# A change to a kernel

A Trainium2 kernel in raw Bass. Each change is traced through the code before it is run; then its result is given, and at the end why.

## The inputs

From the reference program:

~~~python
kernel_name = 'mk_gnn_resnorm_d4_gnn_r8_227f29'
~~~

The reference program's inputs, by name, type and shape:

~~~text
x: float32 [12500, 64]
src: int32 [400000]
dst: int32 [400000]
edge_attr_32: float32 [400000, 32]
edge_attr_64: float32 [400000, 64]
L2_gnn_W1: float32 [64, 64]
L2_gnn_b1: float32 [64]
L2_gnn_W2: float32 [64, 64]
L2_gnn_b2: float32 [64]
L3_gnn_WQ: float32 [64, 64]
L3_gnn_bQ: float32 [64]
L3_gnn_WK: float32 [64, 64]
L3_gnn_bK: float32 [64]
L3_gnn_WV: float32 [64, 64]
L3_gnn_bV: float32 [64]
L3_gnn_WO: float32 [64, 64]
L3_gnn_bO: float32 [64]
L3_gnn_We1: float32 [32, 32]
L3_gnn_be1: float32 [32]
L3_gnn_We2: float32 [32, 8]
L3_gnn_be2: float32 [8]
~~~

## The kernel

This version passes the check below. Parts that the changes do not touch are left out, as marked.

~~~python
import concourse.bass as bass
from concourse import mybir
from contextlib import ExitStack
P = 128
def ring(eng, count, step):
    with eng.Fori(0, count // 2) as g:
        step(2 * g, 0, g)
        step(2 * g + 1, 1, g)
    if count % 2:
        step(count - 1, 0, count // 2)
def chunks(eng, count, step):
    with eng.Fori(0, count) as c:
        step(c)
def in_turn(eng, count, groups, group, start, mid, late, late_at=1):
    def chunk(c, before):
        for q in range(groups):
            group(c, q)
            if before is not None and q == 0:
                mid(before)
            if before is not None and q == late_at:
                late(before)
        start(c)
    chunk(0, None)
    with eng.Fori(0, count - 1) as c:
        chunk(c + 1, c)
    mid(count - 1)
    late(count - 1)
def nothing(*_):
    pass
class Chain:
    def __init__(self, eng, sem, base=0):
        self.eng, self.sem, self.base, self.n = eng, sem, base, 0
    def __call__(self, ins):
        self.n += 1
        ins.then_inc(self.sem, 1)
        self.eng.wait_ge(self.sem, self.base + self.n)
def build_gnn(nc, x, src, dst, ea32, ea64, W1, b1, W2, b2, WQ, bQ, WK, bK, WV, bV, WO, bO,
              We1, be1, We2, be2, out):
    F32, I32, BF16, I16 = mybir.dt.float32, mybir.dt.int32, mybir.dt.bfloat16, mybir.dt.int16
    ALU, ACT, AX = mybir.AluOpType, mybir.ActivationFunctionType, mybir.AxisListType
    N, F = x.shape
    E = src.shape[0]
    D32 = ea32.shape[1]
    H = be2.shape[0]
    DK = F // H
    EP = E // P
    T = 125
    NB = EP // T
    TS = 25
    NS = T // TS
    NT = -(-N // P)
    NPAD = NT * P
    LAST = N - (NT - 1) * P
    CT = 14
    NC = NT // CT
    DB = 625
    NR = E // DB
    SC = 7
    W = F
    HB = 2 * NT // 2
    WB = 4
    NBH = P // 2 // WB
    GH = 7
    GC = NT // GH
    GB = 4
    QB = [GB] * (CT // GB) + [CT % GB]
    NQ = len(QB)
    MS = 4
    G4 = P // D32
    MG = 16
    NG = -(-T // MG)
    JB = MG // G4
    HT = CT // 2
    W3 = F + 2 * H
    A3 = F + H
    BIG = 1.5e38
    LOW = 1.0e30
    EPS = 1e-5
    nc_ctx = ExitStack()
    with nc_ctx as ctx:
        def dram(name, shape, dt=F32):
            return nc.dram_tensor(name, shape, dt).ap()
        def sem(name):
            return ctx.enter_context(nc.semaphore(name))
# ... lines 85 to 98 left out
        def keep(name, shape, dt=F32):
            return ctx.enter_context(nc.sbuf_tensor(name, shape, dt))
        inside = keep("inside", [P, EP], BF16)
        ident = keep("ident", [P, P])
# ... lines 103 to 138 left out
        fold = keep("fold", [P, F])
# ... lines 140 to 150 left out
        AR = nc.sbuf_bytes_remaining // 4 // 16 * 16 - 64
        arena = keep("arena", [P, AR])
        used = [0]
        def lay(shape, dt=F32, at=None):
            n = 1
            for s in shape[1:]:
                n *= s
            if at is not None:
                used[0] = at
            o = used[0]
            used[0] += -(-n // 16) * 16
            assert used[0] <= AR, (used[0], AR)
            v = arena[:, o:o + n]
            if dt is not F32:
                v = v.bitcast(dt)
            if len(shape) == 2:
                return v
            names = "abcd"[:len(shape) - 1]
            return v.rearrange("p (%s) -> p %s" % (" ".join(names), " ".join(names)),
                               **dict(zip(names, shape[1:])))
# ... lines 171 to 201 left out
        zc = lay([P, CT, F], at=AR - CT * F * 5 - 16)
        zT = lay([P, HT * P])
        kv_o = lay([P, CT, 2 * F])
        q_o = lay([P, CT, F])
        got64 = arena[:, node_end:node_end + NT * F].rearrange("p (a b) -> p a b", a=NT)
        rows12 = lay([P, 2, T, F], at=node_end)
        parts = lay([P, NT, 3 * F // 2], at=node_end + NT * F).bitcast(BF16)
        adj_i = lay([P, MS, GB, GH * P // 2]).bitcast(BF16)
        sum_a = lay([P, GB * P])
        sum_b = lay([P, GB * P])
        assert used[0] <= AR - CT * F * 5 - 16
        kv = lay([P, NS, TS, 2 * F], at=0)
        qf = lay([P, T, F])
        acc = lay([P, T + 1, W3])
        prod = lay([P, TS, F])
        score = lay([P, TS, H])
        arg = lay([P, 2, TS, H])
        keepf = lay([P, T, H])
        bias_i = lay([P, 2, T, H])
        ea_in = lay([P, T * D32])
        ea_T = lay([P, JB * P])
        mlp_h = lay([P, JB * P])
        seam_m = lay([P, 8, P], at=0)
        psum = ctx.enter_context(nc.psum_tensor("psum", [P, 8, 512], F32))
        bank = [psum[:, i, :] for i in range(8)]
        s_ident = sem("s_ident")
        s_iota = sem("s_iota")
        s_zeroed = sem("s_zeroed")
        s_dst = sem("s_dst")
        s_samp = sem("s_samp")
        s_wt = sem("s_wt")
        s_wt_cp = sem("s_wt_cp")
        s_wt_T = sem("s_wt_T")
        s_ends = sem("s_ends")
        s_ends_bc = sem("s_ends_bc")
        s_samp_f = sem("s_samp_f")
        s_samp_bc = sem("s_samp_bc")
        s_chain = sem("s_chain")
        s_setup_done = sem("s_setup_done")
        s_level1 = sem("s_level1")
        s_found = [sem(f"s_found{i}") for i in range(2)]
# ... lines 243 to 260 left out
            def __init__(self, name):
                self.t = sem(f"{name}_seam_transposed")
                self.scan = sem(f"{name}_seam_scanned")
                self.back = sem(f"{name}_seam_back")
                self.row = sem(f"{name}_seam_row")
                self.sum = sem(f"{name}_seam_sum")
                self.put = sem(f"{name}_seam_put")
        edge_seam = Seam("edge")
        gathered = [[sem(f"edge_gathered{j}{i}") for i in range(2)] for j in range(2)]
        class EdgePass:
            def __init__(self, i, name, table, scan, maximum, rows):
                self.i, self.table, self.scan, self.maximum, self.rows = i, table, scan, maximum, rows
                self.v = [i * ((NB + 1) // 2), i * (NB // 2)]
                self.gathered = gathered[i // 2]
                self.g0 = [v * T * 16 for v in ((NB + 1) // 2, NB // 2)] if i % 2 else [0, 0]
                self.mask0 = NB * (i + 1) if i else 0
                self.carry0 = i * (NB + 1) + 1
# ... lines 278 to 280 left out
        node_ztc = sem("node_zt_copied")
# ... lines 282 to 284 left out
        class NodeStage:
            def __init__(self, chain0, norm0, rows0, z0, mm0, got, got0):
                self.norm0, self.rows0, self.z0, self.mm0 = norm0 * NC, rows0 * NC, z0 * NC, mm0 * NC
                self.chain0 = chain0 * NC
                self.got = got_sems[got]
                self.got0 = [got0 * ((NC + 1) // 2), got0 * (NC // 2)]
# ... lines 291 to 296 left out
        n2 = NodeStage(23, 2, 2, 0, 0, "layer", 1)
        n3 = NodeStage(27, 2, 3, 1, 1, "layer", 2)
        n4 = NodeStage(40, 3, 4, 3, 2, "n4", 0)
        ea_seam, a_seam = Seam("ea"), Seam("att")
# ... lines 301 to 313 left out
        s_win = sem("s_win")
        s_win_idx = sem("s_win_idx")
        s_flag_in = sem("s_flag_in")
        s_flag_T = sem("s_flag_T")
        s_flag = sem("s_flag")
        b_pair = sem("b_pair")
        b_turned = sem("b_turned")
        b_keys = sem("b_keys")
        b_hot = sem("b_hot")
        b_count = sem("b_count")
        b_out = sem("b_out")
        b_stored = [sem(f"b_stored{i}") for i in range(2)]
        m_split = sem("m_split")
        m_used = sem("m_used")
        m_loaded = [sem(f"m_loaded{i}") for i in range(MS)]
        m_done = sem("m_done")
        m_copied = sem("m_copied")
        m_folded = sem("m_folded")
        m_got = sem("m_got")
        x_loaded = sem("x_loaded")
        x_pad = sem("x_pad")
        x3_loaded = sem("x3_loaded")
        x3_stored = sem("x3_stored")
        qkv_mm = sem("qkv_mm")
        qkv_copied = sem("qkv_copied")
        q_tab = sem("q_tab")
        q_scat = sem("q_scat")
        q_free = sem("q_free")
        q_first = sem("q_first")
        q_first_put = sem("q_first_put")
        a_idx = [sem(f"a_idx{i}") for i in range(2)]
# ... lines 345 to 364 left out
        s_slow = sem("s_slow")
        begun = sem("begun")
        src_v = src.rearrange("(p t) -> p t", p=P)
        dst_v = dst.rearrange("(p t) -> p t", p=P)
# ... lines 369 to 372 left out
        def scan_v(s):
            return s.rearrange("(p t) f -> p (t f)", p=P)
        def tiles(t):
            return t.rearrange("(t p) f -> p t f", p=P)
        def flat(v):
            return v.rearrange("p a b -> p (a b)")
        def over(v, n):
            a = v.shape[1]
            return v.rearrange("p (a o) -> p a o", o=1).to_broadcast([v.shape[0], a, n])
        def chunk(v, c):
            return v[:, bass.ds(c * CT, CT), :]
# ... lines 384 to 386 left out
        def _(sp):
# ... lines 388 to 411 left out
            def edge_pass(p, layer0=False):
# ... lines 413 to 418 left out
                def step(k, b, n, more=2):
                    sp.wait_ge(p.gathered[b], (n + 1) * (16 * T) + p.g0[b])
                    if more > 1:
                        sp.dma_start(idx_st[:, b, :], src_v[:, bass.ds((k + 2) * T, T)]).then_inc(e_idx[b], 16)
                    if layer0:
                        sp.wait_ge(ea_scanned, k + 1)
                        sp.dma_start(scan_v(scan_ea)[:, bass.ds(k * (T * F), T * F)], flat(eat)).then_inc(ea_stored, 16)
                        sp.dma_start(q_edge_v[:, bass.ds(k * (T * F), T * F)].rearrange("p (a b) -> p a b", a=5),
                                     zeros_z.rearrange("p (o b) -> p o b", o=1).to_broadcast([P, 5, T * F // 5])).then_inc(s_zero_edge, 16)
                        if more > 0:
                            sp.wait_ge(ea_stored, (k + 1) * 16)
                            sp.wait_ge(ea_carry, k + 2)
                            sp.dma_start(flat(eat), ea64_v[:, bass.ds((k + 1) * (T * F), T * F)]).then_inc(ea_loaded, 16)
                    sp.wait_ge(e_scanned[b], n + (p.v[b] + 1))
                    sp.dma_start(scan_v(p.scan)[:, bass.ds(k * (T * F), T * F)], flat(p.rows[:, b])).then_inc(e_stored[b], 16)
                    sp.wait_ge(e_stored[b], (n + (p.v[b] + 1)) * 16)
                    sp.sem_inc(e_free[b], 1)
# ... lines 436 to 445 left out
                sp.sem_inc(e_all_stored, 1)
            def product_loads(layer, late):
                def group(c, q):
                    nb = QB[q]
                    for k in range(GC):
                        i = (q * GC + k) % MS
                        h, g = divmod(k, GC // 2)
                        sp.wait_ge(m_used, c * (NQ * GC) + (layer * NC * NQ * GC + q * GC + k + 1))
                        sp.dma_start(adj_i[:, i, 0:nb, :],
                                     adj[h][bass.ds(c * CT + q * GB, nb), :, g * GH:(g + 1) * GH, :]
                                     .rearrange("b p h d -> p b (h d)")).then_inc(m_loaded[i], 16)
                in_turn(sp, NC, NQ, group, nothing, nothing, late, NQ - 2)
            def layer(i, p, store, late):
                with sp.If(fast == 1):
                    product_loads(i, late)
                with sp.Else():
                    edge_pass(p)
                    chunks(sp, NC, store)
            def store_rows(s, table, rows):
                def step(c):
                    sp.wait_ge(node_rows, c + (s.rows0 + 1))
                    sp.dma_start(chunk(tiles(table), c), chunk(rows, c)).then_inc(e_table, 16)
                return step
# ... lines 469 to 477 left out
            def tables(c):
                sp.wait_ge(node_rows, c + (n3.rows0 + 1))
                sp.dma_start(chunk(tiles(tab_x3), c), chunk(xcur, c)).then_inc(x3_stored, 16)
                sp.wait_ge(qkv_copied, (c + 1) * HT)
                sp.dma_start(chunk(tiles(tab_kv), c), kv_o).then_inc(q_tab, 16)
                sp.dma_start(chunk(tiles(tab_q), c), q_o).then_inc(q_tab, 16)
# ... lines 484 to 529 left out
        def _(pool):
            def gather(dst_ap, table, idx):
                return pool.indirect_dma_start(dst_ap, None, table, bass.IndirectOffsetOnAxis(ap=idx, axis=0))
            def scatter(table, idx, src_ap):
                return pool.indirect_dma_start(table, bass.IndirectOffsetOnAxis(ap=idx, axis=0), src_ap, None)
            pool.memset(ident[:, :], 0.0).then_inc(s_ident, 1)
            pool.iota(node_id[:, :], [[P, NT]], base=0, channel_multiplier=1, allow_small_or_imprecise_dtypes=True).then_inc(s_iota, 1)
            pool.iota(small[:, 0:1], [[0, 1]], base=0, channel_multiplier=1, allow_small_or_imprecise_dtypes=True).then_inc(s_iota, 1)
# ... lines 538 to 541 left out
            def edge_block(p, k, b, n):
                pool.wait_ge(e_idx[b], (n + (p.v[b] + 1)) * 16)
                pool.wait_ge(e_free[b], n + (p.v[b] + p.i + 1))
                pool.wait_ge(e_carry, k + p.carry0)
                pool.sem_inc(begun, 1)
                for t in range(T):
                    gather(p.rows[:, b, t, :], p.table, idx_st[:, b, t:t + 1]).then_inc(p.gathered[b], 16)
            def edge_pass(p):
                ring(pool, NB, lambda k, b, n: edge_block(p, k, b, n))
            def seam_fix(scan, sm, i=1, width=F):
                gather(seam_row[:, 0:W3 if width == A3 else F], scan, seam_idx[:, :]).then_inc(sm.row, 16)
                pool.wait_ge(sm.sum, i)
                scatter(scan, seam_idx[:, :], seam_row[:, 0:W3 if width == A3 else F]).then_inc(sm.put, 16)
                pool.wait_ge(sm.put, 16 * i)
            def fetch_nodes(sems, visits, pieces):
                per = 16 * CT * len(pieces)
                for c in range(NC):
                    if c >= 2:
                        pool.wait_ge(sems[c % 2], per * (c // 2 + visits[c % 2]))
                    for t in range(c * CT, (c + 1) * CT):
                        for rows, scan in pieces:
                            gather(rows[:, t, :], scan, end_idx[:, t:t + 1]).then_inc(sems[c % 2], 16)
# ... lines 564 to 586 left out
            def layer(s, p, scan):
                with pool.If(fast == 0):
                    pool.wait_ge(e_table, p.i * 16 * NC)
                    edge_pass(p)
                    pool.wait_ge(e_all_stored, p.i + 1)
                    seam_fix(scan, edge_seam, p.i + 1)
                    fetch_nodes(s.got, s.got0, [(got64, scan)])
# ... lines 594 to 599 left out
            for c in range(NC):
                pool.wait_ge(qkv_copied, HT * (c + 1))
                for t in range(CT):
                    scatter(q_edge, q_idx[:, c * CT + t:c * CT + t + 1], q_o[:, t, :]).then_inc(q_scat, 16)
# ... lines 604 to 609 left out
            def att(k, b, n):
                pool.wait_ge(a_idx[b], (n + 1) * 16)
                for u in range(NS):
                    pool.wait_ge(a_free[u], k + 1)
                    pool.sem_inc(begun, 1)
                    for t in range(TS):
                        i = u * TS + t
                        gather(kv[:, u, t, :], tab_kv, idx_st[:, b, i:i + 1]).then_inc(a_kv[u], 16)
# ... lines 618 to 622 left out
        def _(act):
            for i, w in enumerate((w1_bd, w2_bd)):
                act.wait_ge(s_wt_T, i + 1)
                act.activation(w[:, :], bank[i][:, 0:P], ACT.Copy).then_inc(s_wt_cp, 1)
            act.wait_ge(s_samp, 16)
            act.activation(samp_f[0:1, :], samp_i[0:1, :], ACT.Copy).then_inc(s_samp_f, 1)
            act.wait_ge(s_samp_bc, 1)
            act.activation(samp_bc[:, 0:512], bank[2][:, :], ACT.Copy).then_inc(s_samp_f, 1)
            act.activation(samp_bc[:, 512:NR], bank[3][:, 0:NR - 512], ACT.Copy).then_inc(s_samp_f, 1)
            def mlp(k, b, groups):
                for q in groups:
                    act.wait_ge(mlp_T, k * NG + (q + 1))
                    act.activation(ea_T, bank[0], ACT.Copy).then_inc(mlp_Tc, 1)
                    act.wait_ge(mlp_z, k * NG + (q + 1))
                    act.activation(mlp_h, bank[1], ACT.Silu, bias=be1_col[:, :]).then_inc(mlp_a, 1)
                    t0 = min(q * MG, T - MG)
                    act.wait_ge(mlp_b, k * NG + (q + 1))
                    act.activation(flat(bias_i[:, b, t0:t0 + MG, :]), bank[2][:, 0:MG * H], ACT.Copy).then_inc(mlp_bc, 1)
            def conv(c, b, n):
                act.wait_ge(s_found[b], (n + 1) * (16 * SC))
                act.wait_ge(s_found_used[b], n + 1)
                act.activation(flat(found_f[:, b]), flat(found[:, b]), ACT.Copy).then_inc(s_found_f[b], 1)
            ring(act, NT // SC, conv)
            act.wait_ge(s_sqrt, 1)
            act.activation(dis[:, :], deg1[:, :], ACT.Sqrt).then_inc(s_sqrt, 1)
            def pair(j):
                act.wait_ge(b_turned, j + 1)
                act.activation(keys, psum[:, 6, 0:2 * P].rearrange("p (a b) -> p a b", a=2), ACT.Copy).then_inc(b_keys, 1)
                for h in range(2):
                    act.wait_ge(b_stored[h], j * 32 + 32)
                    act.sem_inc(begun, 1)
                    with act.Fori(0, NBH // 2) as q:
                        for i in range(2):
# ... lines 656 to 658 left out
                            act.activation(o[:, :, :, bass.ds((2 * q + i) * WB, WB)],
                                           psum[:, 2 * i:2 * i + 2, 0:WB * NT].rearrange("p a (w h) -> p a h w", w=WB),
                                           ACT.Copy).then_inc(b_out, 1)
                    act.wait_ge(b_out, j * (2 * NBH) + ((h + 1) * NBH + 2))
                    for i, a in enumerate(adj):
                        act.dma_start(a[bass.ds(2 * j + h, 1), :, :, :].rearrange("b p h d -> p (b h d)"),
                                      flat(adj_o[:, h, i * (NT // 2):(i + 1) * (NT // 2), :])).then_inc(b_stored[h], 16)
            act.sem_inc(b_out, 2)
            for h in range(2):
                act.sem_inc(b_stored[h], 32)
            chunks(act, NT // 2, pair)
            act.wait_ge(s_flag, 1)
            fast = act.value_load(flag[0:1, 0:1], min_val=0, max_val=1)
            def copy_sums(layer):
                def group(c, q):
                    act.wait_ge(m_done, c * NQ + (layer * NC * NQ + q + 1))
                    for k, v in enumerate((sum_a, sum_b)):
                        for j in range(QB[q] // 2):
                            w = slice(j * 2 * P, (j + 1) * 2 * P)
                            i = act.activation(v[:, w].rearrange("p (a h w) -> p h a w", a=2, h=2),
                                               bank[k][:, w].rearrange("p (h a w) -> p h a w", a=2, h=2), ACT.Copy)
                    i.then_inc(m_copied, 1)
                return group
            def std(s, c):
                act.wait_ge(node_var, c + (s.norm0 + 1))
                act.activation(st[:, 2, :], st[:, 1, :], ACT.Sqrt).then_inc(node_std, 1)
            def copies(s, z):
                act.wait_ge(node_zt, z + s.z0)
                act.activation(zT[:, 0:4 * P], bank[3][:, :], ACT.Copy).then_inc(node_ztc, 1)
                act.activation(zT[:, 4 * P:HT * P], bank[4][:, 0:(HT - 4) * P], ACT.Copy).then_inc(node_ztc, 1)
            def stage3_mid(c):
                copies(n3, 2 * c + 1)
                std(n3, c)
            def stage3_late(c):
                copies(n3, 2 * c + 2)
                act.wait_ge(q_tab, c * 32 + 32)
                act.wait_ge(q_free, c + 1)
                for j in range(HT):
                    act.wait_ge(qkv_mm, c * HT + (j + 1))
                    v = bank[5 + j % 3][:, 0:6 * F].rearrange("p (a b) -> p a b", a=2)
                    act.activation(kv_o[:, 2 * j:2 * j + 2, :], v[:, :, F:3 * F], ACT.Copy)
                    act.activation(q_o[:, 2 * j:2 * j + 2, :], v[:, :, 0:F], ACT.Copy,
                                   scale=float(DK) ** -0.5).then_inc(qkv_copied, 1)
            def layer(i, start, mid=nothing, late=nothing):
                with act.If(fast == 1):
                    in_turn(act, NC, NQ, copy_sums(i), start, mid, late)
                with act.Else():
                    chunks(act, NC, lambda c: (start(c), mid(c), late(c)))
            chunks(act, NC, lambda c: std(n0, c))
            act.sem_inc(q_tab, 32)
            layer(0, lambda c: std(n1, c))
            layer(1, nothing, lambda c: copies(n2, c + 1))
            layer(2, nothing, stage3_mid, stage3_late)
            def att(k, after=None, b=0):
                for u in range(NS):
                    act.wait_ge(a_arg, k * NS + (u + 1))
                    act.activation(acc[:, 1 + u * TS:1 + (u + 1) * TS, F:A3], arg[:, 0], ACT.Exp)
                    act.activation(keepf[:, u * TS:(u + 1) * TS, :], arg[:, 1], ACT.Exp).then_inc(a_exp, 1)
                    if after is not None:
                        mlp(after, b, range(u * NG // (NS - 1), min((u + 1) * NG // (NS - 1), NG)))
            mlp(0, 0, range(NG))
# ... lines 720 to 727 left out
            def stage4(c):
                copies(n4, c + 1)
                std(n4, c)
            chunks(act, NC, stage4)
        @block.tensor
        def _(pe):
            pe.wait_ge(s_ident, 2)
            pe.wait_ge(s_wt, 16 * n_weights)
            for i, w in enumerate((w1_bd, w2_bd)):
                pe.transpose(bank[i][:, 0:P], w[:, :], ident[:, :]).then_inc(s_wt_T, 1)
            pe.wait_ge(s_samp_f, 1)
            pe.wait_ge(s_zeroed, 1)
# ... lines 740 to 742 left out
            for i in range(2):
                pe.matmul(bank[6 + i][:, 0:P], ends_bc[:, i, :], ident[:, :], start=True, stop=True).then_inc(s_ends_bc, 1)
            def mlp(k, b, n):
                for q in range(NG):
# ... lines 747 to 770 left out
            pe.wait_ge(s_flag_in, 1)
            pe.transpose(bank[5][0:1, 0:P], small[:, 4:5], ident[:, :]).then_inc(s_flag_T, 1)
            def pair(j):
                pe.wait_ge(b_pair, j + 1)
                for i in range(2):
                    t = pe.transpose(bank[6][:, i * P:(i + 1) * P], pair_f[:, i, :], ident[:, :])
                t.then_inc(b_turned, 1)
                with pe.Fori(0, NBH) as q:
# ... lines 779 to 786 left out
                                              start=True, stop=True)
                        t.then_inc(b_count, 1)
            pe.sem_inc(b_count, 2)
            chunks(pe, NT // 2, pair)
            def seam_turn(sm, i, tails, ready, extra=1, width=F):
                pe.wait_ge(ready, i * (NB + 1) + extra)
                pe.transpose(bank[6][0:width, 0:P], tails, ident[:, :]).then_inc(sm.t, 1)
                pe.wait_ge(sm.scan, i)
                pe.transpose(bank[7][:, 0:width], seam[0:width, 1, :], ident[0:width, 0:width]).then_inc(sm.back, 1)
            seam_turn(ea_seam, 1, carry_ea[:, :], ea_carry, 0)
            pe.wait_ge(ea_back_read, 1)
            seam_turn(edge_seam, 1, carry[:, :], e_carry)
            pe.wait_ge(s_flag, 1)
            fast = pe.value_load(flag[0:1, 0:1], min_val=0, max_val=1)
            def products(layer):
                def group(c, q):
                    nb = QB[q]
                    g0 = layer * NC * NQ + q
                    top, low = bank[0][:, 0:nb * P], bank[1][:, 0:nb * P]
                    def cols(t):
                        k, i = divmod(t, GH)
                        return adj_i[:, (q * GC + k) % MS, 0:nb, i * P:(i + 1) * P]
                    for t in range(NT):
                        if t % CT == 0 and q == 0:
                            pe.wait_ge(m_split, layer * NC + t // CT + 1)
                        if t % GH == 0:
                            slot, v = (q * GC + t // GH) % MS, (q * GC + t // GH) // MS + 1
                            per = NQ * GC // MS
                            pe.wait_ge(m_loaded[slot], c * (16 * per) + 16 * (layer * NC * per + v))
                        pe.matmul(top.rearrange("p (a b) -> p a b", a=nb), parts[:, t, 0:2 * F], cols(t),
                                  start=t == 0, stop=t == NT - 1)
                        if t % 2:
                            for a in range(2):
                                i = pe.matmul(low[F * a:F * (a + 1), :].rearrange("p (a b) -> p a b", a=nb),
                                              parts[:, t - 1 + a, 2 * F:3 * F], cols(t - 1 + a),
                                              start=t == 1, stop=t == NT - 1, tile_position=(0, F * a))
                            n = (t + 1) // GH - (t - 1) // GH
                            if t == NT - 1:
                                i.then_inc(m_done, 1)
                            elif n:
                                i.then_inc(m_used, 1)
                    pe.wait_ge(m_copied, c * NQ + (g0 + 1))
                    pe.sem_inc(m_used, 1)
                    pe.wait_ge(m_got, c * NQ + (g0 + 1))
                    for k in range(nb):
                        for n, v in enumerate((sum_a, sum_b)):
                            i = pe.matmul(bank[2][:, k * F:(k + 1) * F], v[:, k * P:(k + 1) * P], fold[:, :],
                                          start=n == 0, stop=n == 1)
                    i.then_inc(m_folded, 1)
                return group
            def layer(i, mid=nothing, late=nothing):
                with pe.If(fast == 1):
                    if i == 0:
                        pe.sem_inc(m_used, MS)
                    in_turn(pe, NC, NQ, products(i), nothing, mid, late)
                with pe.Else():
                    seam_turn(edge_seam, i + 2, carry[:, :], e_carry)
                    chunks(pe, NC, lambda c: (mid(c), late(c)))
            def product(s, z, w, brow):
                pe.wait_ge(node_ztc, (z + s.z0) * 2)
                for h, (a, b) in enumerate(((0, 4), (4, HT))):
                    n = 2 * (b - a)
                    pe.matmul(bank[5 + h][:, 0:n * F].rearrange("p (a b) -> p a b", a=n), ones_row[:, :],
                              brow[:, :].rearrange("p (o b) -> p o b", o=1).to_broadcast([1, n, F]), start=True, stop=False)
                    for j in range(a, b):
                        i = pe.matmul(bank[5 + h][:, (j - a) * P:(j - a + 1) * P], zT[:, j * P:(j + 1) * P], w[:, :],
                                      start=False, stop=j == b - 1)
                i.then_inc(node_mm, 1)
            def turn(s, z, v):
                pe.wait_ge(node_z, z + s.z0)
                for j in range(HT):
                    i = pe.transpose(bank[3 + j // 4][:, (j % 4) * P:(j % 4 + 1) * P], v(j), ident[:, :])
                i.then_inc(node_zt, 1)
            def from_z(j):
                return flat(zc[:, 2 * j:2 * j + 2, :])
            def stage2(c):
                turn(n2, c + 1, from_z)
                product(n2, c + 1, w1_bd, b1_row)
            def stage3_mid(c):
                turn(n3, 2 * c + 1, from_z)
                product(n3, 2 * c + 1, w2_bd, b2_row)
            def stage3_late(c):
                turn(n3, 2 * c + 2, from_z)
                pe.wait_ge(node_ztc, (2 * c + (n3.z0 + 2)) * 2)
                for j in range(HT):
                    if j >= 3:
                        pe.wait_ge(qkv_copied, c * HT + (j - 2))
                    pe.matmul(bank[5 + j % 3][:, 0:6 * F].rearrange("p (a b) -> p a b", a=2), ones_row[:, :],
                              bqkv_row[:, :].rearrange("p (o b) -> p o b", o=1).to_broadcast([1, 2, 3 * F]), start=True, stop=False)
                    pe.matmul(bank[5 + j % 3][:, 0:6 * F], zT[:, j * P:(j + 1) * P], wqkv_bd[:, :], start=False, stop=True)\
                      .then_inc(qkv_mm, 1)
            def stage4(c):
                turn(n4, c + 1, from_z)
                product(n4, c + 1, wo_bd, bo_row)
            layer(0)
            layer(1, stage2)
            layer(2, stage3_mid, stage3_late)
            ring(pe, NB, mlp)
            pe.wait_ge(a_tail, 1)
            pe.transpose(bank[6][0:A3, 0:P], seam_m[:, 0, 0:A3], ident[:, :])
            pe.transpose(bank[5][0:A3, 0:P], seam_m[:, 1, 0:A3], ident[:, :]).then_inc(a_seam.t, 1)
            pe.wait_ge(a_seam.scan, 1)
            pe.transpose(bank[7][:, 0:A3], seam_m[0:A3, 5, :], ident[0:A3, 0:A3])
            pe.transpose(bank[4][:, 0:A3], seam_m[0:A3, 2, :], ident[0:A3, 0:A3]).then_inc(a_seam.back, 1)
            chunks(pe, NC, stage4)
        @block.vector
        def _(dve):
# ... lines 894 to 902 left out
            ch(dve.tensor_copy(first_idx[:, :], dst_i[:, 0:1]))
            for i, c in enumerate((0, EP - 1)):
                ch(dve.tensor_copy(ends_bc[:, i, :], dst_f[:, c:c + 1].to_broadcast([P, P])))
            dve.sem_inc(s_ends, 1)
# ... lines 907 to 912 left out
            dve.wait_ge(s_ends_bc, 2)
            first, last = bank[6][:, 0:P], bank[7][:, 0:P]
            ch(dve.tensor_copy(ends_bc[:, 0, :], first))
            ch(dve.memset(same[:, 0:1], 0.0))
            ch(dve.tensor_tensor(same[:, 1:P], ends_bc[:, 0, 1:P], last[:, 0:P - 1], ALU.is_equal))
            ch(dve.memset(through[:, 0:1], 0.0))
            ch(dve.tensor_tensor(through[:, 1:P], ends_bc[:, 0, 0:P - 1], last[:, 0:P - 1], ALU.is_equal))
            ch(dve.tensor_tensor(through[:, :], through[:, :], same[:, :], ALU.mult))
            for a, b in ((same, same_neg), (through, through_neg)):
# ... lines 922 to 934 left out
            def run_scan(p, buf, c, mask, chain, maximum):
                for f in range(F):
                    i = dve.tensor_tensor_scan(buf[:, :, f], mask, buf[:, :, f], c[:, f:f + 1],
                                               ALU.add if maximum else ALU.mult, ALU.max if maximum else ALU.add)
                return i
            def mask_of(k, out, low=None):
                m = inside[:, bass.ds(k * T, T)]
                if low is None:
                    return dve.tensor_scalar(out, m, 1.0, None, ALU.mult)
                return dve.tensor_scalar(out, m, 1.0, low, ALU.subtract, ALU.mult)
            def gather_scan(p, k, b, n):
                dve.wait_ge(p.gathered[b], (n + 1) * (16 * T) + p.g0[b])
                dve.wait_ge(e_carry, k + (p.carry0 + 1))
                run_scan(p, p.rows[:, b], carry, blk_mask[:, 0, :], None, p.maximum).then_inc(e_scanned[b], 1)
                dve.wait_ge(e_scanned[b], n + (p.v[b] + 1))
                dve.tensor_copy(carry[:, :], p.rows[:, b, T - 1, :]).then_inc(e_carry, 1)
            def edge_pass(p):
                dve.sem_inc(e_carry, 1)
                def step(k, b, n):
                    mask_of(k, blk_mask[:, 0, :]).then_inc(e_mask, 1)
                    dve.wait_ge(e_mask, k + (p.mask0 + 1))
                    gather_scan(p, k, b, n)
                ring(dve, NB, step)
# ... lines 958 to 981 left out
                def step(k, b, n, pairs=2):
                    mask_of(k, blk_mask[:, 1, :]).then_inc(e_mask, 1)
                    mask_of(k, blk_mask[:, 0, :], BIG).then_inc(e_mask, 1)
                    dve.wait_ge(e_mask, k * 2 + 2)
                    dve.wait_ge(ea_loaded, (k + 1) * 16)
                    dve.wait_ge(ea_carry, k + 1)
                    run_scan(p0, eat, carry_ea, blk_mask[:, 1, :], None, False).then_inc(ea_scanned, 1)
                    dve.wait_ge(ea_scanned, k + 1)
                    dve.tensor_copy(carry_ea[:, :], eat[:, T - 1, :]).then_inc(ea_carry, 1)
                    count_pair(2 * k)
                    gather_scan(p0, k, b, n)
                    if pairs > 1:
                        count_pair(2 * k + 1)
# ... lines 995 to 1011 left out
            def seam_add(sm, i, maximum):
                dve.wait_ge(sm.back, i)
                dve.wait_ge(sm.row, 16 * i)
                dve.tensor_tensor(seam_row[:, 0:F], seam_row[:, 0:F], bank[7][:, 0:F],
                                  ALU.max if maximum else ALU.add).then_inc(sm.sum, 1)
            for b in range(2):
                dve.sem_inc(s_found_used[b], 1)
            def count(c, b, n):
                dve.wait_ge(s_found_f[b], n + 1)
                for i in range(SC):
                    t = c * SC + i
                    dve.tensor_scalar(junk_s, found_f[:, b, i, :], node_id[:, bass.ds(t, 1)], 0.0, ALU.is_lt, ALU.add,
                                      accum_out=cnt[:, bass.ds(t, 1)]).then_inc(s_search, 1)
                    dve.wait_ge(s_search, t + (NT + 1))
                dve.sem_inc(s_found_used[b], 1)
# ... lines 1027 to 1096 left out
            def copy_rows(layer):
                def group(c, q):
                    nb = QB[q]
                    dve.wait_ge(m_folded, c * NQ + (layer * NC * NQ + q + 1))
                    dve.tensor_scalar(got64[:, bass.ds(c * CT + q * GB, nb), :], bank[2][:, 0:nb * F].rearrange("p (a b) -> p a b", a=nb),
                                      1.0, None, ALU.mult).then_inc(m_got, 1)
                    if q == NQ - 1:
                        dve.wait_ge(m_got, c * NQ + (layer * NC * NQ + NQ + 1))
                return group
            def gathered_rows(p, s):
                edge_pass(p)
                seam_scan(edge_seam, p.i + 1, False, Chain(dve, slow_chain, (p.i - 1) * 3))
                seam_add(edge_seam, p.i + 1, False)
                def step(c, b, n):
                    dve.wait_ge(s.got[b], (n + (s.got0[b] + 1)) * (16 * CT))
                    dve.tensor_tensor(chunk(got64, c), chunk(got64, c), over(cols(has, c), F), ALU.mult).then_inc(s_slow, 1)
                ring(dve, NC, step)
                dve.wait_ge(s_slow, p.i * NC)
            def layer(i, p, s, cur, start, mid=nothing, late=nothing, first=nothing):
                with dve.If(fast == 1):
                    product_rows(i, cur)
                    first()
                    in_turn(dve, NC, NQ, copy_rows(i), start, mid, late)
                with dve.Else():
                    gathered_rows(p, s)
                    first()
                    chunks(dve, NC, lambda c: (start(c), mid(c), late(c)))
            def cols(v, c):
                return v[:, bass.ds(c * CT, CT)]
            def norm(s, ch, c):
                ch(dve.reduce_sum(st[:, 0, :], ln_a[:, :, :], AX.X))
                ch(dve.tensor_scalar(st[:, 0, :], st[:, 0, :], 1.0 / F, None, ALU.mult))
                ch(dve.tensor_tensor(ln_a[:, :, :], ln_a[:, :, :], over(st[:, 0, :], F), ALU.subtract))
                ch(dve.tensor_tensor(ln_b[:, :, :], ln_a[:, :, :], ln_a[:, :, :], ALU.mult))
                ch(dve.reduce_sum(st[:, 1, :], ln_b[:, :, :], AX.X))
                ch(dve.tensor_scalar(st[:, 1, :], st[:, 1, :], 1.0 / F, EPS, ALU.mult, ALU.add))
                dve.sem_inc(node_var, 1)
                dve.wait_ge(node_std, c + (s.norm0 + 1))
                ch(dve.reciprocal(st[:, 3, :], st[:, 2, :]))
                ch(dve.tensor_tensor(chunk(xcur, c), ln_a[:, :, :], over(st[:, 3, :], F), ALU.mult))
            def stage0(c, b, n):
                ch = Chain(dve, node_chain, c * 10 + n0.chain0)
                dve.wait_ge(n0.got[b], (n + 1) * (16 * CT))
                ch(dve.tensor_tensor(ln_a[:, :, :], chunk(got64, c), over(cols(has, c), F), ALU.mult))
                ch(dve.tensor_tensor(ln_a[:, :, :], ln_a[:, :, :], chunk(xcur, c), ALU.add))
                norm(n0, ch, c)
                assert ch.n == 10
                dve.sem_inc(node_rows, 1)
            dve.wait_ge(x_loaded, 32)
            ring(dve, NC, stage0)
            def before1():
                dve.wait_ge(e_table, 16 * NC)
                for b in range(2):
                    dve.wait_ge(ea_got[b], (NC + 1 - b) // 2 * (16 * CT))
            def stage1(c):
                ch = Chain(dve, node_chain, c * 13 + n1.chain0)
                ch(dve.tensor_tensor(ln_a[:, :, :], chunk(got_ea, c), over(cols(has, c), F), ALU.mult))
                ch(dve.tensor_tensor(ln_a[:, :, :], ln_a[:, :, :], chunk(got64, c), ALU.add))
                ch(dve.tensor_tensor(ln_b[:, :, :], chunk(xcur, c), over(cols(deg1, c), F), ALU.mult))
                ch(dve.tensor_tensor(ln_a[:, :, :], ln_a[:, :, :], ln_b[:, :, :], ALU.add))
                norm(n1, ch, c)
                ch(dve.tensor_tensor(chunk(tcur, c), chunk(xcur, c), over(cols(dis, c), F), ALU.mult))
                assert ch.n == 13
                dve.sem_inc(node_rows, 1)
            layer(0, p1, n1, xcur, stage1, first=before1)
            def conv_in(s, c, n):
                ch = Chain(dve, node_chain, c * n + s.chain0)
                ch(dve.tensor_tensor(zc, chunk(got64, c), chunk(tcur, c), ALU.add))
                ch(dve.tensor_tensor(zc, zc, over(cols(dis, c), F), ALU.mult))
                dve.sem_inc(node_z, 1)
            def halves():
                for h, (a, e) in enumerate(((0, 8), (8, CT))):
                    yield a, e, bank[5 + h][:, 0:(e - a) * F].rearrange("p (a b) -> p a b", b=F)
            def stage2(c):
                ch = Chain(dve, node_chain, c * 4 + (n2.chain0 + 2))
                dve.wait_ge(node_mm, c + (n2.mm0 + 1))
                for a, e, v in halves():
                    ch(dve.scalar_tensor_tensor(tcur[:, bass.ds(c * CT + a, e - a), :], v, 0.0,
                                                over(dis[:, bass.ds(c * CT + a, e - a)], F), ALU.max, ALU.mult))
                assert ch.n == 2
                dve.sem_inc(node_rows, 1)
            layer(1, p2, n2, tcur, lambda c: conv_in(n2, c, 4), stage2)
            def stage3(c):
                ch = Chain(dve, node_chain, c * 13 + (n3.chain0 + 2))
                dve.wait_ge(node_mm, c + (n3.mm0 + 1))
                for a, e, v in halves():
                    ch(dve.tensor_tensor(ln_a[:, a:e, :], v, xcur[:, bass.ds(c * CT + a, e - a), :], ALU.add))
                norm(n3, ch, c)
                ch(dve.tensor_scalar(zc, chunk(xcur, c), 1.0, None, ALU.mult))
                assert ch.n == 11
                dve.sem_inc(node_z, 1)
                dve.sem_inc(node_rows, 1)
            def late(c):
                dve.wait_ge(node_zt, 2 * c + (n3.z0 + 2))
                dve.sem_inc(begun, 1)
            layer(2, p3, n3, tcur, lambda c: conv_in(n3, c, 13), stage3, late)
# ... lines 1193 to 1198 left out
            KA = 1 + 1 + NS * 7 + 2
            def heads(v):
                return v.rearrange("p a (h d) -> p a h d", h=H)
            def per_feature(v):
                return v.rearrange("p a (h o) -> p a h o", o=1).to_broadcast([P, TS, H, DK])
# ... lines 1204 to 1248 left out
            def spread(out, m):
                dve.tensor_copy(out[:, 0:F].rearrange("p (h d) -> p h d", h=H), m.rearrange("p (h o) -> p h o", o=1).to_broadcast([P, H, DK]))
                return dve.tensor_copy(out[:, F:A3], m)
# ... lines 1252 to 1285 left out
            def stage4(c, b, n):
                ch = Chain(dve, node_chain, c * 14 + n4.chain0)
                dve.wait_ge(n4.got[b], (n + 1) * (16 * CT))
                g = chunk(got, c)
                ch(dve.tensor_scalar(rden[:, :, :], g[:, :, F:A3], 1e-12, None, ALU.add))
                ch(dve.reciprocal(rden[:, :, :], rden[:, :, :]))
                ch(dve.tensor_tensor(heads(zc), heads(g[:, :, 0:F]),
                                     rden[:, :, :].rearrange("p a (h o) -> p a h o", o=1).to_broadcast([P, CT, H, DK]), ALU.mult))
                ch(dve.tensor_tensor(zc, zc, over(cols(has, c), F), ALU.mult))
                dve.sem_inc(node_z, 1)
                dve.wait_ge(node_mm, c + (n4.mm0 + 1))
                for a, e, v in halves():
                    ch(dve.tensor_tensor(ln_a[:, a:e, :], v, xcur[:, bass.ds(c * CT + a, e - a), :], ALU.add))
                norm(n4, ch, c)
                assert ch.n == 14
                dve.sem_inc(node_rows, 1)
            dve.wait_ge(x3_loaded, 16)
            ring(dve, NC, stage4)
_INS = ['x', 'src', 'dst', 'edge_attr_32', 'edge_attr_64', 'L2_gnn_W1', 'L2_gnn_b1', 'L2_gnn_W2', 'L2_gnn_b2',
        'L3_gnn_WQ', 'L3_gnn_bQ', 'L3_gnn_WK', 'L3_gnn_bK', 'L3_gnn_WV', 'L3_gnn_bV', 'L3_gnn_WO', 'L3_gnn_bO',
        'L3_gnn_We1', 'L3_gnn_be1', 'L3_gnn_We2', 'L3_gnn_be2']
def kernel(**inputs):
# ... lines 1308 to 1313 left out
    for name in _INS:
        a = _np.ascontiguousarray(inputs[name])
        arrays[f"in_{name}_dram"] = a
        args.append(nc.dram_tensor(f"in_{name}_dram", a.shape, _mybir.dt.from_np(a.dtype), kind="ExternalInput").ap())
    out = nc.dram_tensor("out_0_dram", inputs["x"].shape, _mybir.dt.float32, kind="ExternalOutput").ap()
# ... lines 1319 to 1322 left out
~~~

## The check

Each version is built for the chip and then run in the instruction-level simulator with its race detector on. The run must end, and the outputs must be finite and agree with the reference within bounds. A version can fail by a data race, a semaphore race, a deadlock, NaN or inf, wrong values, a read of memory that it has not written, or a refusal by the build. The simulator fills memory that was never written with NaN and refuses most reads of bytes that still belong to an earlier tile.

## Change 1, to the kernel above

~~~diff
--- before.py
+++ after.py
@@ -11,7 +11,9 @@
 def chunks(eng, count, step):
     with eng.Fori(0, count) as c:
         step(c)
-def in_turn(eng, count, groups, group, start, mid, late, late_at=1):
+def nothing(*_):
+    pass
+def in_turn(eng, count, groups, group, start, mid, late, late_at=1, finish=nothing):
     def chunk(c, before):
         for q in range(groups):
             group(c, q)
@@ -23,10 +25,9 @@
     chunk(0, None)
     with eng.Fori(0, count - 1) as c:
         chunk(c + 1, c)
+    finish()
     mid(count - 1)
     late(count - 1)
-def nothing(*_):
-    pass
 class Chain:
     def __init__(self, eng, sem, base=0):
         self.eng, self.sem, self.base, self.n = eng, sem, base, 0
@@ -224,6 +225,8 @@
         seam_m = lay([P, 8, P], at=0)
         psum = ctx.enter_context(nc.psum_tensor("psum", [P, 8, 512], F32))
         bank = [psum[:, i, :] for i in range(8)]
+        sums = ((bank[0], bank[1]), (bank[3], bank[4]))
+        turned = [(7, 0, 4), (2, GB * F, 2), (6, 3 * P, 1)]
         s_ident = sem("s_ident")
         s_iota = sem("s_iota")
         s_zeroed = sem("s_zeroed")
@@ -672,11 +675,12 @@
             def copy_sums(layer):
                 def group(c, q):
                     act.wait_ge(m_done, c * NQ + (layer * NC * NQ + q + 1))
-                    for k, v in enumerate((sum_a, sum_b)):
+                    act.sem_inc(m_used, 1)
+                    for k, v in zip(sums[q % 2], (sum_a, sum_b)):
                         for j in range(QB[q] // 2):
                             w = slice(j * 2 * P, (j + 1) * 2 * P)
                             i = act.activation(v[:, w].rearrange("p (a h w) -> p h a w", a=2, h=2),
-                                               bank[k][:, w].rearrange("p (h a w) -> p h a w", a=2, h=2), ACT.Copy)
+                                               k[:, w].rearrange("p (h a w) -> p h a w", a=2, h=2), ACT.Copy)
                     i.then_inc(m_copied, 1)
                 return group
             def std(s, c):
@@ -684,8 +688,11 @@
                 act.activation(st[:, 2, :], st[:, 1, :], ACT.Sqrt).then_inc(node_std, 1)
             def copies(s, z):
                 act.wait_ge(node_zt, z + s.z0)
-                act.activation(zT[:, 0:4 * P], bank[3][:, :], ACT.Copy).then_inc(node_ztc, 1)
-                act.activation(zT[:, 4 * P:HT * P], bank[4][:, 0:(HT - 4) * P], ACT.Copy).then_inc(node_ztc, 1)
+                j = 0
+                for k, a, n in turned:
+                    i = act.activation(zT[:, j * P:(j + n) * P], bank[k][:, a:a + n * P], ACT.Copy)
+                    j += n
+                i.then_inc(node_ztc, 1)
             def stage3_mid(c):
                 copies(n3, 2 * c + 1)
                 std(n3, c)
@@ -799,10 +806,18 @@
             pe.wait_ge(s_flag, 1)
             fast = pe.value_load(flag[0:1, 0:1], min_val=0, max_val=1)
             def products(layer):
+                g0 = layer * NC * NQ
+                def fold_sums(c, q):
+                    pe.wait_ge(m_copied, c * NQ + (g0 + q + 1))
+                    pe.wait_ge(m_got, c * NQ + (g0 + q + 1))
+                    for k in range(QB[q]):
+                        for n, v in enumerate((sum_a, sum_b)):
+                            i = pe.matmul(bank[2][:, k * F:(k + 1) * F], v[:, k * P:(k + 1) * P], fold[:, :],
+                                          start=n == 0, stop=n == 1)
+                    i.then_inc(m_folded, 1)
                 def group(c, q):
                     nb = QB[q]
-                    g0 = layer * NC * NQ + q
-                    top, low = bank[0][:, 0:nb * P], bank[1][:, 0:nb * P]
+                    top, low = sums[q % 2][0][:, 0:nb * P], sums[q % 2][1][:, 0:nb * P]
                     def cols(t):
                         k, i = divmod(t, GH)
                         return adj_i[:, (q * GC + k) % MS, 0:nb, i * P:(i + 1) * P]
@@ -825,25 +840,23 @@
                                 i.then_inc(m_done, 1)
                             elif n:
                                 i.then_inc(m_used, 1)
-                    pe.wait_ge(m_copied, c * NQ + (g0 + 1))
-                    pe.sem_inc(m_used, 1)
-                    pe.wait_ge(m_got, c * NQ + (g0 + 1))
-                    for k in range(nb):
-                        for n, v in enumerate((sum_a, sum_b)):
-                            i = pe.matmul(bank[2][:, k * F:(k + 1) * F], v[:, k * P:(k + 1) * P], fold[:, :],
-                                          start=n == 0, stop=n == 1)
-                    i.then_inc(m_folded, 1)
-                return group
+                        if t == CT - 1:
+                            if q:
+                                fold_sums(c, q - 1)
+                            elif not isinstance(c, int):
+                                fold_sums(c - 1, NQ - 1)
+                return group, lambda: fold_sums(NC - 1, NQ - 1)
             def layer(i, mid=nothing, late=nothing):
                 with pe.If(fast == 1):
                     if i == 0:
                         pe.sem_inc(m_used, MS)
-                    in_turn(pe, NC, NQ, products(i), nothing, mid, late)
+                    group, last = products(i)
+                    in_turn(pe, NC, NQ, group, nothing, mid, late, finish=last)
                 with pe.Else():
                     seam_turn(edge_seam, i + 2, carry[:, :], e_carry)
                     chunks(pe, NC, lambda c: (mid(c), late(c)))
             def product(s, z, w, brow):
-                pe.wait_ge(node_ztc, (z + s.z0) * 2)
+                pe.wait_ge(node_ztc, z + s.z0)
                 for h, (a, b) in enumerate(((0, 4), (4, HT))):
                     n = 2 * (b - a)
                     pe.matmul(bank[5 + h][:, 0:n * F].rearrange("p (a b) -> p a b", a=n), ones_row[:, :],
@@ -854,8 +867,8 @@
                 i.then_inc(node_mm, 1)
             def turn(s, z, v):
                 pe.wait_ge(node_z, z + s.z0)
-                for j in range(HT):
-                    i = pe.transpose(bank[3 + j // 4][:, (j % 4) * P:(j % 4 + 1) * P], v(j), ident[:, :])
+                for j, (k, a) in enumerate((k, a + i * P) for k, a, n in turned for i in range(n)):
+                    i = pe.transpose(bank[k][:, a:a + P], v(j), ident[:, :])
                 i.then_inc(node_zt, 1)
             def from_z(j):
                 return flat(zc[:, 2 * j:2 * j + 2, :])
@@ -867,7 +880,7 @@
                 product(n3, 2 * c + 1, w2_bd, b2_row)
             def stage3_late(c):
                 turn(n3, 2 * c + 2, from_z)
-                pe.wait_ge(node_ztc, (2 * c + (n3.z0 + 2)) * 2)
+                pe.wait_ge(node_ztc, 2 * c + (n3.z0 + 2))
                 for j in range(HT):
                     if j >= 3:
                         pe.wait_ge(qkv_copied, c * HT + (j - 2))
@@ -875,6 +888,8 @@
                               bqkv_row[:, :].rearrange("p (o b) -> p o b", o=1).to_broadcast([1, 2, 3 * F]), start=True, stop=False)
                     pe.matmul(bank[5 + j % 3][:, 0:6 * F], zT[:, j * P:(j + 1) * P], wqkv_bd[:, :], start=False, stop=True)\
                       .then_inc(qkv_mm, 1)
+                pe.wait_ge(qkv_copied, c * HT + HT)
+                pe.sem_inc(begun, 1)
             def stage4(c):
                 turn(n4, c + 1, from_z)
                 product(n4, c + 1, wo_bd, bo_row)
~~~

### Trace

1. Hunks in order.
 - `in_turn` gains `finish`, called before the last `mid`; `nothing` moves above it.
 - `sums` = banks (0,1) and (3,4), picked by q%2. `turned` = bank 7 columns 0:512, bank 2 columns 256:512, bank 6 columns 384:512.
 - `copy_sums` increments `m_used` from ACT after the `m_done` wait and reads `sums[q % 2]`.
 - `copies` reads the three `turned` pieces and increments `node_ztc` once instead of twice.
 - `products`: the fold of group q moves to t == 13 of the next group. The removed PE block held the `m_copied` wait, `pe.sem_inc(m_used, 1)`, the `m_got` wait and the fold.
 - PE `layer` passes `finish=last`. `product` and `stage3_late` halve their `node_ztc` counts. `turn` uses `turned`. `stage3_late` ends with a `qkv_copied` wait and an increment of `begun`.

2. Definitions and shapes. `parts[:, t, 0:2 * F]` fills 128 output partitions, so F = 64. CT = 14, QB = [4,4,4,2], NQ = 4, HT = 7. `turned` holds 4+2+1 = 7 tiles of 128 columns, each within a 512-column bank. `product` fills bank 5 columns 0:512 and bank 6 columns 0:384, disjoint from 384:512. A fold fills bank 2 columns 0:256 at most. `nothing` is defined before its use as a default. All operands are PE writes or ACT/DVE reads of fp32 PSUM, which are legal, and SBUF does not grow.

3. Fold bookkeeping. `chunk(0, None)` passes int 0: q=0 folds nothing, and q=1,2,3 fold 0,1,2. The loop passes an expression c+1, so q=0 folds (c, 3). The finish folds (NC-1, 3). Every group is folded exactly once, in order. DVE `copy_rows` waits for `m_folded` in that same order. The counts agree.

4. Do the double-buffered sums get overwritten early? Group (c,2) writes banks 0,1 again. Group (c,1) at t=13 already waited for `m_copied` of (c,0), so ACT has left those banks. Group (c+1,1) writes banks 3,4 after (c+1,0) at t=13 waited for (c,3). sum_a and sum_b have one copy: ACT writes them for q after `m_done` of q, raised by the last matmul, which follows the t=13 fold of q-1. The Trainium skill's tensor engine page says matmuls complete in program order, so that fold has finished reading. Closed.

5. Bank 2 is shared by folds, turns, ACT and DVE. Mid: `turn` waits for `node_z` from start(c), after DVE's (c,3) copy and its `m_got` wait. The next fold, at t=13 of (c+1,1), follows `product`, which waits for `node_ztc`. Late: group (c+1,1) folds (c+1,0), then `turn` waits for `node_z` 2c+2, which stage3 on DVE raises after copying that fold in queue order, with completion waits behind it. The following fold comes after the `node_ztc` wait in `stage3_late`. No bank 2 collision appears.

6. Banks 6 and 7. `product` writes bank 6 after ACT's last piece signals. DVE's `halves` reads finish before the next `node_z`. The qkv matmuls use banks 5, 6 and 7 after `node_ztc`. ACT reads bank 7 at j=5 and bank 5 at j=6; the new wait for `c * HT + HT` precedes the next turn, which now writes bank 7. Transposes clearing written-bits in 2 or 6 fall between complete accumulation pairs. Counts: `node_ztc` rises once per turn. n2 with z0=0 waits for c+1. n3 waits for 2c+2 and 2c+3, with z0=1. Closed.

7. Can the delayed folds or the qkv wait deadlock? DVE mid(c) follows copy (c+1,0), folded in PE group (c+1,1) at t=13. ACT has copied (c+1,0) before blocking in mid(c), so that fold proceeds. PE late(c) then finds `node_z`. ACT late(c) needs `q_tab` from tables(c-1), which SP issued at q=2 of the previous chunk. No cycle is printed. The middle of the pool's `q_free` code is left out, but its printed scatters need only `qkv_copied`.

8. `m_used` needs its own check. SP waits for `c * (NQ * GC) + (layer * NC * NQ * GC + q * GC + k + 1)`. Initially PE adds MS = 4. In each group PE increments where `n = (t + 1) // GH - (t - 1) // GH` is nonzero: t=7 gives 1, t=13 gives 2-1 = 1, and so on for GC-1 increments. The last of the GC now comes from ACT: `act.wait_ge(m_done, ...)` then `act.sem_inc(m_used, 1)`.

9. Is ACT's increment ordered before PE's next one? Layer 0, group (0,0): after GC-1 PE increments `m_used` = 4 + GC - 1 = GC+3. The last matmul raises `m_done`. ACT is to make it GC+4. PE goes straight into group (0,1), with no wait on ACT before t=13; at t=7 its matmul also increments `m_used`. The t=13 increment is also attached before `fold_sums` waits for `m_copied`. SP's load q=1, k=3 waits for GC+4. Either ACT's increment or PE's t=7 increment can meet it.

10. Could something else order them? PE at t=0 and t=7 waits on `m_loaded` for k=0 and k=1 of group 1, whose loads need `m_used` of GC+1 and GC+2. Both are reached without ACT. `m_split` applies only at q=0. So nothing printed orders the two. A middle trip is worse: ACT may sit in `std(n1, c)` waiting for DVE while PE finishes group (c+1,0) and reaches t=7 of (c+1,1). The last group repeats the pattern.

11. Does the ambiguity damage data? The slot for load GC+3 was last read by group 0's k = GC-1. PE's t=7 matmul completes after those reads, so even the wrong increment implies the slot is free. The values would probably stay right. Yet the wait is met by different increments from two engines, which the check names as a fault in itself. The removed code had every `m_used` increment on PE, with the group's last one behind `m_copied` and before the next group.

12. Forecast. Buffers, banks, counts and progress appear sound. The exposed point is `m_used`: the concurrent increments of ACT and of PE at t=7 (and t=13) against SP's wait. It arises at the first group boundary of the fast path. A semaphore race report is the expected first failure; a pass remains possible if the detector accepts the increments as equally safe.

Verdict before the run: it fails with a semaphore race (chance of passing: 30 in 100).

### Result

The version failed with a semaphore race.

~~~text
SemaphoreRace: PE (I-11971) increments semaphore 202:m_used from 18 to 19 and is not ordered after SP (I-269)'s wait for it >= 18, which can be met by Activation (I-10959) (incremented it to 18) and also by this update: on hardware the wait may pass after either.
~~~

## Trying a fix

Step 9 found it: SP's wait for `m_used` >= 18 is GC+4 (so GC is 14); Activation's increment makes 18, and PE's, 18 to 19, is unordered with that wait. The repair returns the group-end increment to PE, behind `m_done`, not `m_copied`.

~~~diff
--- before.py
+++ after.py
@@ -676,5 +676,4 @@
                 def group(c, q):
                     act.wait_ge(m_done, c * NQ + (layer * NC * NQ + q + 1))
-                    act.sem_inc(m_used, 1)
                     for k, v in zip(sums[q % 2], (sum_a, sum_b)):
                         for j in range(QB[q] // 2):
@@ -846,4 +845,6 @@
                             elif not isinstance(c, int):
                                 fold_sums(c - 1, NQ - 1)
+                    pe.wait_ge(m_done, c * NQ + (g0 + q + 1))
+                    pe.sem_inc(m_used, 1)
                 return group, lambda: fold_sums(NC - 1, NQ - 1)
             def layer(i, mid=nothing, late=nothing):
~~~

After the initial credits too, every `m_used` increment is PE's, and the group-end one stands behind the `m_done` wait, which proves the group's matmul increments, so a later one follows those SP counted. The `m_done` wait proves the group's last matmul has read its slot, and needs only PE's own work, so no cycle arises. Counts and space stay the same. The remaining risk is a fault hidden behind the first, most likely in the shared banks 2, 6 and 7 or in left-out lines. Chance of passing: 82 in 100.

The patched version passed the check.

The pass confirms in the simulator, not on a chip, that ordering the increments ends the reported race and exposes no second failure. It cures the fault: counts and the delayed fold remain. PE gives up queueing the next group's matmuls behind an unfinished last matmul, because it now waits on `m_done` at every group's end. The same pair could instead stand before the next group's first `m_used` increment, with a place of its own after a layer's last group; that was not run.

## Why change 1 failed

The deciding rule comes from the message: a wait must not be one that unordered updates can each meet. An uncounted increment is safe if ordered after the wait, or after the increments that the wait counted. Before the change PE issued them all, the group's last one behind its `m_copied` wait and before the next group.

By the code this race would leave a chip's data right: matmuls complete in program order, so the reused slot's reads are over. No chip run is shown.

The trace in hindsight. The forecast was right, and by the right cause. Step 9 decided it: "Either ACT's increment or PE's t=7 increment can meet it". Step 10 removed the possible orderings, and step 11 correctly judged the slot already free.

Step 6 is false: "n3 waits for 2c+2 and 2c+3, with z0=1". The code sets `z0 * NC`, so `n3.z0` is NC and the waits are 2c+1+NC and 2c+2+NC. Step 5 is false likewise: "`node_z` 2c+2" should be 2c+2+NC. Step 10's "The last group repeats the pattern" is false of a layer's last group: `finish` waits there for `m_copied`, which ACT raises after its `m_used` increment, before PE increments again. None of these changes the finding.

Step 7's `q_tab` argument rested on left-out lines for where `tables` is passed. The patched version's pass settles for the simulator, on the path that it ran, the doubts about banks 2, 6 and 7, the delayed folds and deadlock.

To carry over. When a change moves one of an engine's increments of a counter to another engine, or moves the wait that ordered two engines' increments, check every `wait_ge` on that counter: an increment that the wait does not count, but that could help to meet it in place of a counted one, must be ordered after the wait, or after the increments that it counts.
